# A change to a kernel

A Trainium2 kernel in raw Bass. Each change is traced through the code before it is run; then its result is given, and at the end why.

## The inputs

From the reference program:

~~~python
kernel_name = 'mk_conv_seq_d2_conv_nchw128_r4_8f1e76'
~~~

The reference program's inputs, by name, type and shape:

~~~text
x: float32 [8, 32, 32, 32]
L0_conv_ln1_g: float32 [32]
L0_conv_ln1_b: float32 [32]
L0_conv_scale: float32 [1]
L0_conv_q1: float32 [32, 32, 1, 1]
L0_conv_q3: float32 [32, 32, 3, 3]
L0_conv_k1: float32 [32, 32, 1, 1]
L0_conv_k3: float32 [32, 32, 3, 3]
L0_conv_v1: float32 [32, 32, 1, 1]
L0_conv_v3: float32 [32, 32, 3, 3]
L0_conv_o_w: float32 [32, 32, 1, 1]
L0_conv_ln2_g: float32 [32]
L0_conv_ln2_b: float32 [32]
L0_conv_g1: float32 [64, 32, 1, 1]
L0_conv_g3: float32 [64, 64, 3, 3]
L0_conv_i1: float32 [64, 32, 1, 1]
L0_conv_i3: float32 [64, 64, 3, 3]
L0_conv_r1: float32 [32, 64, 1, 1]
L1_conv_conv1_w: float32 [32, 32, 3, 3]
L1_conv_conv1_b: float32 [32]
L1_conv_conv2_w: float32 [32, 32, 3, 3]
L1_conv_conv2_b: float32 [32]
L1_conv_mask_w: float32 [32, 32, 3, 3]
L1_conv_mask_b: float32 [32]
L1_conv_q_w: float32 [32, 32, 1, 1]
L1_conv_q_b: float32 [32]
L1_conv_k_w: float32 [32, 32, 1, 1]
L1_conv_k_b: float32 [32]
L1_conv_v_w: float32 [32, 32, 1, 1]
L1_conv_v_b: float32 [32]
~~~

## The kernel

This version passes the check below. Parts that the changes do not touch are left out, as marked.

~~~python
from contextlib import ExitStack
import concourse.bass as bass
from concourse import mybir
F32 = mybir.dt.float32
BF16 = mybir.dt.bfloat16
ALU = mybir.AluOpType
ACT = mybir.ActivationFunctionType
AX = mybir.AxisListType
P = 128
B, C, H, W = 8, 32, 32, 32
PAIRS = B // 2
R = P // C
RH = H // R
BLK = RH * W
PW = W + 2
PLANE = (H + 2) * W
D = 4
EC = 64
# ... lines 19 to 21 left out
TH, TW = 4, 8
KH, KW = TH + 2, TW + 2
KEYS = KH * KW
TA, TB = RH // TH, W // TW
UNITS = 2 * TA * TB
UPB = UNITS // 2
KSLOT = 64
GI_BANKS = (1, 2, 0, 3)
K_EQ, K_HEAD, K_SELJ, K_AVG, K_ID, K_WIN = 0, 32, 160, 164, 292, 420
K_END = K_WIN + UPB * KEYS
V_BC1, V_BC2, V_BM, V_BQ, V_BK, V_BV, V_SCALE, V_LN, V_OW = 0, 1, 2, 3, 4, 5, 6, 7, 7 + 4 * W
V_END = V_OW + D * C
WD = W // D
SLOTS = D + 3
I_MEAN, I_SHIFT, I_MOMENT, I_WAIT, I_BLOCK_VAR, I_VAR, I_RSTD = range(7)
class Signal:
    def __init__(self, sem, per_pair, start):
        counts = [per_pair] * PAIRS if isinstance(per_pair, int) else per_pair
        self.sem, self.counts, self.start = sem, counts, start
# ... lines 41 to 43 left out
    def before(self, pair):
        return self.at(pair, 0)
    def done(self, pair):
        return self.at(pair, self.counts[pair])
def build(nc, x, shape_consts, vectors, w1_qkv, w3_qkv, w1_gi, w3_gi, conv_w, l1_qkv, r1_t, out):
    with ExitStack() as ctx:
        def sb(name, shape, dt=F32):
            return ctx.enter_context(nc.sbuf_tensor(name, shape, dt))
# ... lines 52 to 54 left out
        def signal(name, per_pair, start=0):
            signals.append(Signal(sem(name), per_pair, start))
            return signals[-1]
        ps = ctx.enter_context(nc.psum_tensor("ps", [P, 8, BANK], F32))
        kc = sb("kc", [P, K_END])
        vec = sb("vec", [P, V_END])
# ... lines 61 to 79 left out
        out_s = [sb(f"out_s_{n}", [P, 2, BLK]) for n in (1, 2)]
# ... lines 81 to 90 left out
        ln_s = [sb(f"ln_s_{n}", [P, 4, 2 * RH]) for n in (1, 2)]
        qk_t = sb("qk_t", [P, 2, BANK])
        v4 = sb("v4", [P, 2, BLK])
        sc_m = sb("sc_m", [P, 2 * D, C])
        sc_d = sb("sc_d", [P, 2 * D])
        sm = sb("sm", [P, 4, 2 * D])
        mix_p = sb("mix_p", [P, 2, D, C])
        mix_s = sb("mix_s", [P, 2, C])
        mix = sb("mix", [P, 2, R, C])
        gate = sb("gate", [P, 2, BANK])
        gi = sb("gi", [P, 2, BANK])
        hn = sb("hn", [P, 2, BLK])
        hc = sb("hc", [P, 2, BLK])
        st6 = sb("st6", [P, 2, 6])
        st = sb("st", [P, 2, 2])
        inorm_v = sb("inorm_v", [P, 7, 2])
        th = sb("th", [P, 2 * BLK])
        msk = [sb(f"msk_{n}", [P, 2 * BLK]) for n in (1, 2)]
        omm = [sb(f"omm_{n}", [P, 2 * BLK]) for n in (1, 2)]
        xm = sb("xm", [P, 2, RH + 2, PW])
        q_rows = sb("q_rows", [P, UNITS, TH * TW])
        k_h = sb("k_h", [P, 2, RH + 2, PW])
        xw = sb("xw", [P, UNITS, KEYS])
        v_t = sb("v_t", [P, UNITS // 2, P])
        prob = sb("prob", [P, UNITS, KSLOT])
        wsm = sb("wsm", [P, 3, UNITS])
        p_t = sb("p_t", [P, UNITS // 2 * R, 2, TH * TW])
        out1 = sb("out1", [P, 2 * BLK])
        res = [sb(f"res_{n}", [P, 2 * BLK]) for n in (1, 2)]
        pv = sb("pv", [P, 2 * BLK])
        dif = sb("dif", [P, 2 * BLK])
        table_in = sb("table_in", [P, 1])
        busy = sb("busy", [P, BANK], BF16)
        s_consts, s_vec = sem("shape_consts_loaded"), sem("vectors_loaded")
        s_w_qkv, s_w_gi = sem("qkv_weights_loaded"), sem("gate_info_weights_loaded")
        s_diag, s_x0 = sem("other_weights_loaded"), sem("first_image_loaded")
        s_zero, s_zero_bd, s_late = sem("planes_cleared"), sem("weights_cleared"), sem("window_buffers_cleared")
        s_fold, s_wready = sem("folds_in_psum"), sem("constants_prepared")
        s_busy = sem("busy_operand_set")
        copies = [{"dve": [(3, r) for r in range(R)] + [(0, r) for r in range(R)],
                   "act": [(1, 3)] + [(2, r) for r in range(R)],
                   "dma": [(1, r) for r in range(3)]} for _ in range(PAIRS)]
        image_copies = {"dve": [(3, r) for r in range(R)] + [(0, r) for r in range(R)],
                        "act": [(1, r) for r in range(1, R)] + [(2, r) for r in range(R)],
                        "dma": [(1, 0)]}
        copies[1] = {"dve": [(3, r) for r in range(R)] + [(0, 0), (0, 1)],
                     "act": [(1, 2), (1, 3)] + [(2, r) for r in range(R)],
# ... lines 138 to 142 left out
        later = [0] + [1] * (PAIRS - 1)
# ... lines 144 to 146 left out
        first = [1] + [0] * (PAIRS - 1)
# ... lines 148 to 174 left out
        g_c1_sb = signal("conv1_in_sbuf", 1)
        g_in = signal("inorm_steps", 7)
        g_avg = signal("inorm_averages", 2, start=1)
        g_inr = signal("inorm_rstd", 1)
        g_act = signal("conv1_centered", 1, start=1)
        g_win = signal("weights_scaled", 2)
        g_sc = signal("act_scaled", 1)
        g_lr = signal("lrelu_done", 1, start=1)
        g_mk = signal("mask_in_psum", 1)
        g_c2 = signal("conv2_in_psum", 1, start=1)
        g_th = signal("tanh_done", 1)
        g_xm = signal("masked_steps", 2, start=1)
        g_halo = signal("halo_copied", 32)
        g_q = signal("q_in_psum", 1)
        g_k = signal("k_in_psum", 1)
        g_v = signal("v_in_psum", 1, start=1)
        g_q_sb = signal("q_in_sbuf", 1)
        g_k_sb = signal("k_in_sbuf", 2)
        g_v_sb = signal("v_in_sbuf", 2)
        g_s = signal("sims_in_psum", 2, start=1)
# ... lines 195 to 202 stand in the diff
        g_res = signal("residual_steps", 3, start=1)
        g_fin = signal("final_steps", 2, start=1)
        g_out = signal("out_stored", 16, start=1)
        block = ctx.enter_context(nc.Block())
        x_dram, out_dram = [t.rearrange("n p m -> p n m") for t in (x, out)]
        def is_first(pair):
            return pair == 0
        def conv1_bank(early):
            return 0 if early else 4
        def average_bank(early):
            return 2 if early else 5
        def mask_bank(early):
            return 3 if early else 6
        def conv2_bank(early):
            return 6 if early else 7
        def q_bank(early):
            return 0 if early else 4
        def sims_bank(early):
            return 2 if early else 5
        def values_banks(early):
            return (1, 0) if early else (7, 4)
        def flat(t):
            return t.rearrange("p i m -> p (i m)")
# ... lines 226 to 235 left out
        def slot_planes(pair, s, r, images=slice(0, 2)):
# ... lines 237 to 258 left out
        def _(sp):
            def load(dst, loaded, pair):
                sp.dma_start(flat(dst[:, :, :]).unsqueeze(1), x_dram[:, bass.ts(pair, 1), :])\
# ... lines 262 to 264 left out
            sp.dma_start(vec[:, :], vectors).then_inc(s_vec, 16)
# ... lines 266 to 292 left out
            def store(pair):
                sp.wait_ge(g_fin.sem, g_fin.done(pair))
                sp.dma_start(out_dram[:, bass.ts(pair, 1), :], flat(out_s[pair % 2][:, :, :]).unsqueeze(1))\
                  .then_inc(g_out.sem, 16)
# ... lines 297 to 309 left out
            def step(pair, norm):
                if norm:
                    load_norm(pair + 3)
                load_res(pair + 2)
                ln2_planes(pair + 1)
                halo(pair)
                if norm:
                    ln1_planes(pair + 3)
                else:
                    ln2_planes(pair + 2)
                store(pair)
            load_norm(1)
            sp.wait_ge(s_zero, Z_LN1)
            first_planes(0)
            first_planes(1)
            load_res(0)
            ln1_planes(1)
            load_norm(2)
            load_res(1)
            ln1_planes(2)
            step(0, True)
            step(PAIRS - 3, False)
            but_last, last = PAIRS - 2, PAIRS - 1
# ... lines 333 to 339 stand in the diff
            nc.gpsimd.memset(neg_half[:, :], -0.5).then_inc(s_zero, 1)
            nc.gpsimd.memset(ones[:, :], 1.0).then_inc(s_zero, 1)
            def clear(t, done=s_zero):
                nc.gpsimd.memset(t[:], 0.0).then_inc(done, 1)
            def first_rstd(i):
                g, rs, rows = g_im[i], g_im_rs[i], slice(RH * i, RH * i + RH)
                pool.wait_ge(g.sem, g.at(0, 5))
                nc.gpsimd.tensor_tensor(ln_s[0][:, 3, rows], ln_s[0][:, 2, rows], neg_half[:, rows], ALU.pow)\
                  .then_inc(rs.sem, 1)
            def rstd(n, pair):
                g, rs = g_ln[n], g_rs[n]
                pool.wait_ge(g.sem, g.at(pair, 5))
                nc.gpsimd.tensor_tensor(ln_s[n][:, 3, :], ln_s[n][:, 2, :], neg_half[:, :], ALU.pow)\
                  .then_inc(rs.sem, 1)
            def inorm_rstd(pair):
                pool.wait_ge(g_in.sem, g_in.at(pair, 7))
                nc.gpsimd.tensor_tensor(inorm_v[:, I_RSTD, :], inorm_v[:, I_VAR, :], neg_half[:, 0:2], ALU.pow)\
                  .then_inc(g_inr.sem, 1)
            def scaled_weights(pair):
                pool.wait_ge(g_inr.sem, g_inr.done(pair))
                pool.wait_ge(g_c2.sem, g_c2.before(pair))
# ... lines 361 to 365 left out
            def complement(pair):
                g = g_res
                pool.wait_ge(g_xm.sem, g_xm.at(pair, 1))
                if pair > 1:
                    pool.wait_ge(g_fin.sem, g_fin.done(pair - 2))
                nc.gpsimd.tensor_tensor(omm[pair % 2][:, :], ones[:, :], msk[pair % 2][:, :], ALU.subtract).then_inc(g.sem, 1)
            def residual(pair):
# ... lines 373 to 376 left out
                nc.gpsimd.tensor_tensor(dif[:, :], msk[pair % 2][:, :], out1[:, :], ALU.mult).then_inc(g.sem, 1)
                pool.wait_ge(g.sem, g.at(pair, 2))
                nc.gpsimd.tensor_tensor(res[pair % 2][:, :], dif[:, :], flat(x2[pair % 2][:, :, :]), ALU.add)\
                  .then_inc(g.sem, 1)
            def final(pair, behind):
                g = g_fin
                pool.wait_ge(g_pv_sb.sem, g_pv_sb.done(pair))
                pool.wait_ge(g_res.sem, g_res.done(behind))
                nc.gpsimd.tensor_tensor(dif[:, :], pv[:, :], omm[pair % 2][:, :], ALU.mult).then_inc(g.sem, 1)
                pool.wait_ge(g.sem, g.at(pair, 1))
                if pair > 1:
                    pool.wait_ge(g_out.sem, g_out.done(pair - 2))
                nc.gpsimd.tensor_tensor(flat(out_s[pair % 2][:, :, :]), dif[:, :], res[pair % 2][:, :], ALU.add)\
# ... lines 390 to 433 left out
            step(PAIRS - 3, False)
            but_last, last = PAIRS - 2, PAIRS - 1
# ... lines 436 to 444 left out
        def _(act):
# ... lines 446 to 461 left out
            def planes(name, src, dst, src_ready, reader, pair):
# ... lines 463 to 466 left out
                else:
                    act.wait_ge(reader.sem, reader.before(pair))
                    shift_copies(act_copy, src, dst, 1, (R - 1,))
                    shift_copies(act_copy, src, dst, 2, range(R)).then_inc(planes_by[name]["act"].sem, 1)
            def qk_t_evac(pair, i):
                act.wait_ge(g_qkt.sem, g_qkt.at(pair, i + 1))
                act.wait_ge(g_gram.sem, g_gram.before(pair))
                nc.scalar.activation(qk_t[:, i, :], ps[:, i, :], ACT.Copy).then_inc(g_qkt_sb.sem, 1)
            def v4_evac(pair):
                act.wait_ge(g_v4.sem, g_v4.done(pair))
                act.wait_ge(g_y.sem, g_y.before(pair))
                nc.scalar.activation(v4[:, :, :].rearrange("p i m -> p (i m)"), ps[:, 2, :], ACT.Copy)\
                  .then_inc(g_v4_sb.sem, 1)
            def load_exp_table():
                nc.scalar.activation(table_in[:, :], vec[:, V_SCALE:V_SCALE + 1], ACT.Exp)
# ... lines 482 to 484 left out
            def gelu(pair, i):
                act.wait_ge(g_i.sem, g_i.at(pair, 2 * i + 1))
                act.wait_ge(g_gi.sem, g_gi.before(pair))
# ... lines 488 to 495 left out
            def conv1_evac(pair, early=False):
                act.wait_ge(g_in.sem, g_in.at(pair, 1))
                act.wait_ge(g_act.sem, g_act.before(pair))
                nc.scalar.activation(hc[:, :, :].rearrange("p i m -> p (i m)"), ps[:, conv1_bank(early), :],
                                     ACT.Identity, bias=vec[:, V_BC1:V_BC1 + 1]).then_inc(g_c1_sb.sem, 1)
            def tanh_mask(pair, early=False):
                act.wait_ge(g_mk.sem, g_mk.done(pair))
                act.wait_ge(g_xm.sem, g_xm.before(pair))
                nc.scalar.activation(th[:, :], ps[:, mask_bank(early), :], ACT.Tanh, bias=half_bm[:, 0:1], scale=0.5)\
                  .then_inc(g_th.sem, 1)
            def out1_evac(pair, early=False):
                act.wait_ge(g_c2.sem, g_c2.done(pair))
                act.wait_ge(g_res.sem, g_res.before(pair))
                nc.scalar.activation(out1[:, :], ps[:, conv2_bank(early), :], ACT.Identity,
                                     bias=vec[:, V_BC2:V_BC2 + 1])\
                  .then_inc(g_o1.sem, 1)
            def q_evac(pair, early=False):
                act.wait_ge(g_q.sem, g_q.done(pair))
                act.wait_ge(g_s.sem, g_s.before(pair))
                nc.scalar.activation(q_rows[:, :, :].rearrange("p u m -> p (u m)"), ps[:, q_bank(early), :], ACT.Identity,
                                     bias=vec[:, V_BQ:V_BQ + 1]).then_inc(g_q_sb.sem, 1)
            def k_evac(pair, early=False):
                act.wait_ge(g_k.sem, g_k.done(pair))
                for i in range(2):
                    nc.scalar.activation(k_h[:, i, :, :].rearrange("p y x -> p (y x)"),
                                         ps[:, sims_bank(early) + i, 0:(RH + 2) * PW], ACT.Identity,
                                         bias=vec[:, V_BK:V_BK + 1]).then_inc(g_k_sb.sem, 1)
            def v_evac(pair, early=False):
                act.wait_ge(g_v.sem, g_v.done(pair))
                act.wait_ge(g_pv.sem, g_pv.before(pair))
                for h in range(2):
                    nc.scalar.activation(v_t[:, 4 * h:4 * h + 4, :].rearrange("p u m -> p (u m)"),
                                         ps[:, values_banks(early)[h], :], ACT.Copy).then_inc(g_v_sb.sem, 1)
            def key_windows(pair):
                act.wait_ge(g_halo.sem, g_halo.done(pair))
                act.wait_ge(g_v.sem, g_v.before(pair))
                for ia in range(2 * TA):
                    i, a = ia // TA, ia % TA
                    for b in range(TB):
                        ins = nc.scalar.activation(
                            xw[:, TB * ia + b, :].rearrange("p (y x) -> p y x", x=KW),
                            xm[:, i, TH * a:TH * a + KH, TW * b:TW * b + KW], ACT.Copy)
                    ins.then_inc(g_xw.sem, 1)
            def window_exp(pair):
                for h in range(2):
                    act.wait_ge(g_sm.sem, g_sm.at(pair, 2 * h + 2))
                    pr = prob[:, UPB * h:UPB * h + UPB, 0:KEYS]
                    nc.scalar.activation(pr, pr, ACT.Exp).then_inc(g_we.sem, 1)
            def probs_t(pair, early=False):
# ... lines 545 to 551 stand in the diff
                                             ACT.Copy).then_inc(g_t_sb.sem, 1)
            def pv_evac(pair):
                act.wait_ge(g_pv.sem, g_pv.done(pair))
                act.wait_ge(g_fin.sem, g_fin.before(pair))
                nc.scalar.activation(pv[:, :], ps[:, 5, :], ACT.Identity, bias=vec[:, V_BV:V_BV + 1])\
                  .then_inc(g_pv_sb.sem, 1)
            def ln1_planes(pair):
                planes("ln1", ln1_out, sh_ln1, g_ln[0], g_v4, pair)
            def ln2_planes(pair):
                ln2_copies(pair, ([(1, R - 1)] if is_first(pair) else []) + [(2, r) for r in range(R)], done=True)
            def x2_planes(pair):
                planes("x2", x2[pair % 2], sh_x2, g_x2, g_c1, pair)
            def in_planes(pair):
                planes("in", act_c, sh_in, g_lr, g_c2, pair)
            def step(pair, norm):
                load_exp_table()
                if is_first(pair):
                    ln2_copies(1, [(2, r) for r in range(3)])
                else:
                    squares(1, pair + 1)
# ... lines 572 to 584 left out
                out1_evac(pair)
# ... lines 586 to 632 left out
            step(0, True)
            step(PAIRS - 3, False)
            but_last, last = PAIRS - 2, PAIRS - 1
            gelu(last, 0)
            conv1_evac(but_last)
            in_planes(but_last)
            gelu(last, 1)
            load_exp_table()
            x2_planes(last)
            tanh_mask(but_last)
            out1_evac(but_last)
            conv1_evac(last, True)
            q_evac(but_last)
            k_evac(but_last)
            in_planes(last)
            key_windows(but_last)
            window_exp(but_last)
            tanh_mask(last, True)
            v_evac(but_last)
            q_evac(last, True)
# ... lines 653 to 663 stand in the diff
                nc.vector.memset(t[:], 0.0).then_inc(s_zero_bd, 1)
            nc.vector.memset(ln1_out[:, :, :, :], 0.0).then_inc(s_zero_bd, 1)
            nc.vector.memset(busy[:, :], 1.0).then_inc(s_busy, 1)
            def folded_qkv():
                dve.wait_ge(s_fold, 1)
                qk_f = ps[:, 0, 0:12 * C].rearrange("p (d m y o) -> p d m y o", d=2, m=2, o=C)
                for d in range(2):
                    nc.vector.tensor_copy(w_qk[:, :, d, :, :].rearrange("p y m o -> p m y o"), qk_f[:, d])\
                      .then_inc(s_wready, 1)
                nc.vector.tensor_copy(w_v[:, :, :], ps[:, 2, 0:3 * C].rearrange("p (y o) -> p y o", o=C))\
                  .then_inc(s_wready, 1)
            def other_constants():
                dve.wait_ge(s_fold, 2)
                gi_f = ps[0:3 * C, 6, 0:6 * EC].rearrange("p (m y o) -> p m y o", m=2, o=EC)
                nc.vector.tensor_copy(w_gi[:, :, :, :].rearrange("p y m o -> p m y o"), gi_f).then_inc(s_wready, 1)
                nc.vector.reciprocal(inv_scale[:, :], vec[:, V_SCALE:V_SCALE + 1]).then_inc(s_wready, 1)
                nc.vector.tensor_scalar(half_bm[:, :], vec[:, V_BM:V_BM + 1], 0.5, None, ALU.mult)\
                  .then_inc(s_wready, 1)
                dve.wait_ge(s_consts, 16)
                nc.vector.tensor_copy(ident_bf[:, :], kc[:, K_ID:K_ID + P]).then_inc(s_wready, 1)
# ... lines 684 to 688 left out
            def ln_per_row(n, k):
                return ln_s[n][:, k, :].unsqueeze(2).broadcast_to([P, 2 * RH, W])
            def ln_per_col(k):
                return vec[:, V_LN + W * k:V_LN + W * k + W].unsqueeze(1).broadcast_to([P, 2 * RH, W])
            def first_per_row(k, i):
                return ln_s[0][:, k, RH * i:RH * i + RH].unsqueeze(2).broadcast_to([P, RH, W])
            def first_per_col(k):
                return vec[:, V_LN + W * k:V_LN + W * k + W].unsqueeze(1).broadcast_to([P, RH, W])
# ... lines 697 to 704 left out
            def first_var(i):
# ... lines 706 to 709 left out
                nc.vector.tensor_scalar(ln_s[0][:, 2, rows], ln_s[0][:, 1, rows], 1.0 / W, EPS, ALU.mult, ALU.add)\
# ... lines 711 to 744 left out
            def ln_var(n, pair):
# ... lines 746 to 749 left out
                nc.vector.tensor_scalar(ln_s[n][:, 2, :], ln_s[n][:, 1, :], 1.0 / W, EPS, ALU.mult, ALU.add)\
# ... lines 751 to 777 left out
            def planes_read(name, pair):
                for engine, g in planes_by[name].items():
                    if engine != "dve":
                        dve.wait_ge(g.sem, g.before(pair))
            def planes(name, src, dst, src_ready, reader, pair):
# ... lines 783 to 786 left out
                else:
                    dve.wait_ge(reader.sem, reader.before(pair))
# ... lines 789 to 798 left out
            def per_image(col):
                return sm[:, 3, col:col + 2].unsqueeze(2).broadcast_to([P, 2, D])
            def head_scores(pair):
                g = g_score
                dve.wait_ge(g_gram.sem, g_gram.done(pair))
                eq = kc[:, K_EQ:K_EQ + C].unsqueeze(1).broadcast_to([P, 2 * D, C])
# ... lines 805 to 817 left out
            def head_mix(pair):
# ... lines 819 to 826 left out
                for i in range(2):
                    p_b = sm[:, 0, D * i:D * i + D].unsqueeze(2).broadcast_to([P, D, C])
                    ow = vec[:, V_OW:V_OW + D * C].rearrange("p (e o) -> p e o", o=C)
# ... lines 830 to 835 left out
                sel = kc[:, K_SELJ:K_SELJ + R].unsqueeze(2).broadcast_to([P, R, C])
                for i in range(2):
                    mul = nc.vector.tensor_tensor(mix[:, i, :, :], sel,
                                                  mix_s[:, i, :].unsqueeze(1).broadcast_to([P, R, C]), ALU.mult)
                mul.then_inc(g.sem, 1)
            def ln2_center(pair):
                dve.wait_ge(g_y.sem, g_y.done(pair))
                dve.wait_ge(g_x.sem, g_x.done(pair))
                nc.vector.tensor_tensor(flat(x1[pair % 2][:, :, :]), ps[:, 3, :], flat(x_res[:, :, :]), ALU.add)\
# ... lines 845 to 858 left out
            def gated(pair, i):
                dve.wait_ge(g_gelu.sem, g_gelu.at(pair, i + 1))
                dve.wait_ge(g_i.sem, g_i.at(pair, 2 * i + 2))
                dve.wait_ge(g_r1.sem, g_r1.before(pair))
                nc.vector.tensor_tensor(gi[:, i, :], ps[:, GI_BANKS[2 * i + 1], :],
                                        gate[:, i, :], ALU.mult).then_inc(g_gi.sem, 1)
            def x2_sum(pair):
# ... lines 866 to 869 left out
                nc.vector.tensor_tensor(flat(x2[pair % 2][:, :, :]), ps[:, 1, :], flat(x1[pair % 2][:, :, :]), ALU.add)\
                  .then_inc(g_x2.sem, 1)
            def inorm(pair, early=False):
                g = g_in
                dve.wait_ge(g_c1.sem, g_c1.done(pair))
                dve.wait_ge(g_avg.sem, g_avg.before(pair))
# ... lines 876 to 884 left out
                nc.vector.tensor_scalar(inorm_v[:, I_BLOCK_VAR, :], st[:, :, 1], EPS, None, ALU.add)\
                  .then_inc(g.sem, 1)
            def inorm_mean(pair, early=False):
# ... lines 888 to 892 left out
                nc.vector.tensor_scalar(inorm_v[:, I_MEAN, :], ps[:, average_bank(early), 0:2],
                                        vec[:, V_BC1:V_BC1 + 1], None, ALU.add)\
                  .then_inc(g.sem, 1)
                dve.wait_ge(g.sem, g.at(pair, 4))
                for i in range(2):
                    shift = inorm_v[:, I_SHIFT, i:i + 1]
                    ins = nc.vector.scalar_tensor_tensor(
                        out=inorm_v[:, I_MOMENT, i:i + 1], in0=shift, scalar=shift,
                        in1=inorm_v[:, I_BLOCK_VAR, i:i + 1], op0=ALU.mult, op1=ALU.add)
                ins.then_inc(g.sem, 1)
            def center(pair):
                dve.wait_ge(g_c1_sb.sem, g_c1_sb.done(pair))
                dve.wait_ge(g_in.sem, g_in.at(pair, 5))
                dve.wait_ge(g_lr.sem, g_lr.before(pair))
# ... lines 907 to 913 left out
            def lrelu(pair):
                dve.wait_ge(g_c2.sem, g_c2.before(pair))
                dve.wait_ge(g_act.sem, g_act.done(pair))
                planes_read("in", pair)
                nc.vector.scalar_tensor_tensor(out=flat(act_c[:, :, :]), in0=flat(hn[:, :, :]), scalar=SLOPE,
                                               in1=flat(hn[:, :, :]), op0=ALU.mult, op1=ALU.max)\
# ... lines 920 to 922 left out
            def scaled_act(pair):
                dve.wait_ge(g_inr.sem, g_inr.done(pair))
                dve.wait_ge(g_lr.sem, g_lr.done(pair))
                dve.wait_ge(g_xm.sem, g_xm.before(pair))
# ... lines 927 to 930 left out
            def masked(pair):
# ... lines 932 to 934 left out
                nc.vector.tensor_scalar(msk[pair % 2][:, :], th[:, :], 0.5, 0.5, ALU.mult, ALU.add)\
# ... lines 936 to 945 left out
            def window_softmax(pair, early=False):
                g = g_sm
                dve.wait_ge(g_t.sem, g_t.before(pair))
                for h in range(2):
                    units = slice(UPB * h, UPB * h + UPB)
                    sims = ps[:, sims_bank(early) + h, 0:UPB * KEYS].rearrange("p (u k) -> p u k", k=KEYS)
                    dve.wait_ge(g_s.sem, g_s.at(pair, h + 1))
                    nc.vector.reduce_max(wsm[:, 0, units], sims, AX.X).then_inc(g.sem, 1)
                    dve.wait_ge(g.sem, g.at(pair, 2 * h + 1))
                    nc.vector.tensor_tensor(prob[:, units, 0:KEYS], sims, wsm[:, 0, units].unsqueeze(2)
                                            .broadcast_to([P, UPB, KEYS]), ALU.subtract).then_inc(g.sem, 1)
            def window_probs(pair):
                g = g_sm
                for h in range(2):
                    units = slice(UPB * h, UPB * h + UPB)
                    dve.wait_ge(g_we.sem, g_we.at(pair, h + 1))
                    nc.vector.reduce_sum(wsm[:, 1, units], prob[:, units, 0:KEYS], AX.X).then_inc(g.sem, 1)
                    dve.wait_ge(g.sem, g.at(pair, 3 * h + 5))
                    nc.vector.reciprocal(wsm[:, 2, units], wsm[:, 1, units]).then_inc(g.sem, 1)
                    dve.wait_ge(g.sem, g.at(pair, 3 * h + 6))
# ... lines 966 to 988 stand in the diff
                planes("x2", x2[pair % 2], sh_x2, g_x2, g_c1, pair)
            def step(pair, norm):
                if not is_first(pair):
                    ln2_center(pair + 1)
                    ln_var(1, pair + 1)
                inorm(pair)
                inorm_mean(pair)
                center(pair)
                variance(pair)
                lrelu(pair)
                in_planes(pair)
                head_scores(pair + 2)
                if is_first(pair):
                    ln2_copies(1, [(0, 3)], done=True)
                else:
                    ln2_apply(pair + 1)
                scaled_act(pair)
                head_max(pair + 2)
                masked(pair)
                head_mix(pair + 2)
# ... lines 1009 to 1069 left out
            step(PAIRS - 3, False)
            but_last, last = PAIRS - 2, PAIRS - 1
            inorm(but_last)
            inorm_mean(but_last)
            center(but_last)
            variance(but_last)
            lrelu(but_last)
            in_planes(but_last)
            gated(last, 0)
            scaled_act(but_last)
            gated(last, 1)
            x2_all(last)
            masked(but_last)
            inorm(last, True)
            inorm_mean(last, True)
            center(last)
            variance(last, True)
            lrelu(last)
            in_planes(last)
            scaled_act(last)
# ... lines 1090 to 1098 stand in the diff
            pe.wait_ge(s_w_qkv, 32)
            pe.wait_ge(s_zero_bd, 4)
            for d in range(2):
                for m in range(2):
                    for s in range(3):
                        at, q = 3 * C * (2 * d + m), C * (s + d)
                        nc.tensor.matmul(ps[q:q + C, 0, at:at + 3 * C], w1a[:, C * m:C * m + C],
                                         w3a[:, s, m, :], start=True, stop=True)
            for s in range(3):
                mm = nc.tensor.matmul(ps[C * s:C * s + C, 2, 0:3 * C], w1a[:, 2 * C:3 * C], w3a[:, s, 2, :],
                                      start=True, stop=True)
            mm.then_inc(s_fold, 1)
            pe.wait_ge(s_w_gi, 32)
            for m in range(2):
                for s in range(3):
                    mm = nc.tensor.matmul(ps[C * s:C * s + C, 6, 3 * EC * m:3 * EC * m + 3 * EC],
                                          w1b[:, C * m:C * m + C], w3b[:, s, m, :], start=True, stop=True)
            mm.then_inc(s_fold, 1)
            def stay_busy(n, bank, at=0):
                for _ in range(n):
                    nc.tensor.matmul(ps[:, bank, at:BANK], busy[:, 0:P], busy[:, 0:BANK - at],
                                     start=True, stop=True)
            def block_conv(planes, bank, weight):
                for dy in range(3):
                    for r in range(R):
                        mm = nc.tensor.matmul(ps[C * r:C * r + C, bank, :], weight(dy),
                                              plane(planes)[:, :, RH * r + dy:RH * r + dy + RH, 0:W],
                                              start=(dy == 0), stop=(dy == 2))
                return mm
# ... lines 1128 to 1133 left out
            def qk(pair, i, halves=(0, 1)):
# ... lines 1135 to 1138 left out
                if i == 1 and not is_first(pair):
                    pe.wait_ge(g_x2.sem, g_x2.before(pair - 1))
                for h in halves:
                    for d in range(0, D, 2):
                        to = ps[:, i, 2 * P * h:2 * P * h + 2 * P]\
                            .rearrange("p (m d c) -> p d m c", m=2, d=D)[:, d:d + 2, :, :]
                        for dy in range(3):
                            y = H // 2 * h + dy
                            mm = nc.tensor.matmul(to, sh_ln1[pair % 2][:, d, i, WD * y:WD * y + P],
                                                  w_qk[:, dy, :, :, :].rearrange("p d m c -> p (d m c)"),
                                                  start=(dy == 0), stop=(dy == 2), skip_group_check=True)
                if 1 in halves:
                    mm.then_inc(g_qkt.sem, 1)
            def v_by_head(pair, rows=range(3)):
                for dy in rows:
                    for d in range(D):
                        mm = nc.tensor.matmul(ps[C * d:C * d + C, 2, :], w_v[:, dy, :],
                                              sh_ln1[pair % 2][:, d, :, WD * dy:WD * dy + WD * H],
                                              start=(dy == 0), stop=(dy == 2))
                if 2 in rows:
                    mm.then_inc(g_v4.sem, 1)
            def gram(pair):
                if not is_first(pair):
                    pe.wait_ge(g_x1.sem, g_x1.done(pair - 1))
                for i in range(2):
                    pe.wait_ge(g_qkt_sb.sem, g_qkt_sb.at(pair, i + 1))
                    t = qk_t[:, i, :].rearrange("p (h m k) -> p h m k", h=2, m=2)
                    for h in range(2):
                        mm = nc.tensor.matmul(ps[:, 3, P * i:P * i + P], t[:, h, 1, :], t[:, h, 0, :],
                                              start=(h == 0), stop=(h == 1))
                mm.then_inc(g_gram.sem, 1)
# ... lines 1170 to 1173 left out
            def attn_out(pair):
                pe.wait_ge(g_score.sem, g_score.done(pair))
                pe.wait_ge(g_v4_sb.sem, g_v4_sb.done(pair))
                for i in range(2):
                    mm = nc.tensor.matmul(ps[:, 3, BLK * i:BLK * i + BLK],
                                          mix[:, i, :, :].rearrange("p j o -> p (j o)"), v4[:, i, :],
                                          start=True, stop=True)
                mm.then_inc(g_y.sem, 1)
# ... lines 1182 to 1185 left out
            def gate_info(pair, n, rows=range(3)):
                xs = plane(sh_ln2[pair % 2])
                for dy in rows:
                    for h in range(2):
                        y = H // 2 * h + dy
                        mm = nc.tensor.matmul(ps[EC * h:EC * h + EC, GI_BANKS[n], :], w_gi[:, dy, n % 2, :],
                                              xs[:, n // 2, y:y + H // 2, 0:W], start=(dy == 0), stop=(dy == 2))
                if 2 in rows:
                    mm.then_inc(g_i.sem, 1)
            def reduce_1(pair):
                pe.wait_ge(g_gi.sem, g_gi.done(pair))
                for r in range(R):
                    mm = nc.tensor.matmul(ps[C * r:C * r + C, 1, :], w_r1[:, r // 2, :],
                                          gi[:, :, BLK * (r % 2):BLK * (r % 2) + BLK], start=True, stop=True)
                mm.then_inc(g_r1.sem, 1)
            def conv1(pair, early=False):
                if not early:
                    pe.wait_ge(g_t_sb.sem, g_t_sb.before(pair))
                planes_ready("x2", pair)
                block_conv(sh_x2, conv1_bank(early), lambda dy: w_conv[:, 0, dy, :]).then_inc(g_c1.sem, 1)
            def average_mean(pair, early=False):
                avg = kc[:, K_AVG:K_AVG + P]
                pe.wait_ge(g_in.sem, g_in.at(pair, 2))
                if not early:
                    pe.wait_ge(g_pv_sb.sem, g_pv_sb.before(pair))
# ... lines 1211 to 1216 left out
            def refine_conv(k, bank, images):
                for i in images:
                    for dy in range(3):
                        for r in range(R):
                            mm = nc.tensor.matmul(ps[C * r:C * r + C, bank, BLK * i:BLK * i + BLK],
# ... lines 1222 to 1224 left out
                return mm
            def mask_conv(pair, early=False, images=(0, 1)):
                planes_ready("in", pair)
                pe.wait_ge(g_win.sem, g_win.done(pair))
                mm = refine_conv(1, mask_bank(early), images)
                if 1 in images:
                    mm.then_inc(g_mk.sem, 1)
            def conv2(pair, early=False, images=(0, 1)):
                mm = refine_conv(0, conv2_bank(early), images)
                if 1 in images:
                    mm.then_inc(g_c2.sem, 1)
            def window_q(pair, early=False):
                pe.wait_ge(g_xm.sem, g_xm.done(pair))
                for ia in range(2 * TA):
                    i, a = ia // TA, ia % TA
                    rhs = xm[:, i, 1 + TH * a:1 + TH * a + TH, 1:1 + W]\
                        .rearrange("p y (b x) -> p b y x", x=TW)
                    mm = nc.tensor.matmul(ps[:, q_bank(early), P * ia:P * ia + P], w_bd[:, 0, :], rhs, start=True, stop=True)
                mm.then_inc(g_q.sem, 1)
            def window_k(pair, early=False, busy_for=0):
                if not early:
                    pe.wait_ge(g_pv_sb.sem, g_pv_sb.before(pair))
                    stay_busy(busy_for, 5)
# ... lines 1248 to 1250 left out
                for i in range(2):
                    mm = nc.tensor.matmul(ps[:, sims_bank(early) + i, 0:(RH + 2) * PW], w_bd[:, 1, :],
                                          xm[:, i, :, :].rearrange("p y x -> p (y x)"), start=True, stop=True)
                mm.then_inc(g_k.sem, 1)
            def window_v(pair, early=False):
                if not early:
                    pe.wait_ge(g_o1.sem, g_o1.done(pair))
                pe.wait_ge(g_q_sb.sem, g_q_sb.done(pair))
                pe.wait_ge(g_xw.sem, g_xw.done(pair))
                for u in range(UNITS):
                    half, t = u % 2, u // 2
                    mm = nc.tensor.matmul(ps[KSLOT * half:KSLOT * half + KEYS, values_banks(early)[t // 4],
                                             P * (t % 4):P * (t % 4) + P],
                                          xw[:, u, :], w_bd[:, 2, :], start=True, stop=True)
                mm.then_inc(g_v.sem, 1)
            def window_scores(pair, early=False):
                pe.wait_ge(g_q_sb.sem, g_q_sb.done(pair))
                pe.wait_ge(g_k_sb.sem, g_k_sb.done(pair))
                for bank in range(2):
                    nc.tensor.matmul(ps[:, sims_bank(early) + bank, 0:UPB * KEYS], ident_bf[:, :], win_bf[:, :],
                                     start=True, stop=False, skip_group_check=True)
                    for n in range(UPB):
                        u = UPB * bank + n
                        i, a, b = u // (TA * TB), u // TB % TA, u % TB
                        for r in range(R):
                            rows = slice(C * r, C * r + C)
                            mm = nc.tensor.matmul(ps[rows, sims_bank(early) + bank, KEYS * n:KEYS * n + KEYS],
                                                  q_rows[rows, u, :],
# ... lines 1279 to 1286 stand in the diff
                    mm = nc.tensor.transpose(ps[:, values_banks(early)[t // 4], P * (t % 4):P * (t % 4) + P],
                                             prob[:, 2 * t:2 * t + 2, :].rearrange("p u k -> p (u k)"),
                                             kc[:, K_ID:K_ID + P])
                    if t % 4 == 3:
# ... lines 1291 to 1297 stand in the diff
                    for r in range(R):
                        o = ps[C * r:C * r + C, sims_bank(early), :]\
                            .rearrange("p (i a y b x) -> p i a b y x", i=2, a=TA, b=TB, x=TW)
                        mm = nc.tensor.matmul(o[:, i, a, b:b + 2, :, :], v_t[:, t, C * r:C * r + C],
                                              p_t[:, R * t + r, :, :].rearrange("p h m -> p (h m)"),
                                              start=True, stop=True)
                mm.then_inc(g_pv.sem, 1)
            def step(pair, norm):
                if not is_first(pair):
                    attn_out(pair + 1)
                qk(pair + 2, 0)
                conv1(pair)
                average_mean(pair)
                qk(pair + 2, 1, (0,))
                average_var(pair)
                qk(pair + 2, 1, (1,))
                gram(pair + 2)
                v_by_head(pair + 2)
                mask_conv(pair)
                by_head(pair + 2)
                conv2(pair)
                front_read(pair + 2)
                if norm:
                    planes_ready("ln2", pair + 1)
                    gate_info(pair + 1, 0, (0,))
                else:
                    stay_busy(4, 5)
# ... lines 1325 to 1336 left out
                window_v(pair)
# ... lines 1338 to 1341 left out
                probs_transposed(pair)
                if norm:
                    stay_busy(4, 6)
# ... lines 1345 to 1348 left out
            stay_busy(12, 5)
            pe.wait_ge(g_im[0].sem, g_im[0].done(0))
            stay_busy(5, 5)
# ... lines 1352 to 1359 left out
            stay_busy(8, 5)
            attn_out(0)
            stay_busy(5, 5)
# ... lines 1363 to 1367 left out
            stay_busy(2, 5)
# ... lines 1369 to 1379 left out
            stay_busy(7, 5)
# ... lines 1381 to 1383 left out
            step(PAIRS - 3, False)
            but_last, last = PAIRS - 2, PAIRS - 1
# ... lines 1386 to 1388 left out
            window_out(PAIRS - 3)
# ... lines 1390 to 1393 left out
            average_var(but_last)
            gate_info(last, 1, (2,))
            gate_info(last, 2)
            gate_info(last, 3)
            mask_conv(but_last, images=(0,))
            reduce_1(last)
            mask_conv(but_last, images=(1,))
            conv2(but_last)
            conv1(last, True)
            window_q(but_last)
            average_mean(last, True)
            window_k(but_last)
            average_var(last, True)
            window_scores(but_last)
            stay_busy(3, 1)
            mask_conv(last, True)
            window_v(but_last)
            window_q(last, True)
            pe.wait_ge(g_sm.sem, g_sm.at(but_last, 4))
            conv2(last, True, images=(0,))
# ... lines 1414 to 1425 stand in the diff
    p = np.arange(P)
    c = np.zeros((P, K_END), np.float32)
    c[:, K_EQ:K_EQ + C] = p[:, None] % C == np.arange(C)
    c[:, K_HEAD:K_HEAD + P] = (p[:, None] // C == p // C) & (p[:, None] % C // D == p % C // D)
    c[:, K_SELJ:K_SELJ + R] = p[:, None] % D == np.arange(R)
    c[:, K_AVG:K_AVG + P] = (p[:, None] % C == p % C) / R
    c[:, K_ID:K_ID + P] = np.eye(P)
    y, x = p[:, None] % (TH * TW) // TW, p[:, None] % TW
    ky, kx = np.arange(KEYS) // KW, np.arange(KEYS) % KW
    near = (ky >= y) & (ky <= y + 2) & (kx >= x) & (kx <= x + 2)
    c[:, K_WIN:K_END] = np.tile(np.where(near, 0.0, -1e30), (1, UPB))
    return c
def kernel(**inputs):
    import numpy as np
    import concourse.bacc as bacc
    from concourse.bass_utils import run_bass_kernel_spmd
    a = {k: np.asarray(v) for k, v in inputs.items()}
    L0 = {k[8:]: v for k, v in a.items() if k.startswith("L0_conv_")}
    L1 = {k[8:]: v for k, v in a.items() if k.startswith("L1_conv_")}
    def by_partition(v):
# ... lines 1446 to 1452 left out
    arrays = {
        "x": a["x"].reshape(PAIRS, 2, C, R, BLK).transpose(0, 3, 2, 1, 4).reshape(PAIRS, P, 2 * BLK),
# ... lines 1455 to 1475 left out
    args.append(nc.dram_tensor("out_x", (PAIRS, P, 2 * BLK), F32, kind="ExternalOutput").ap())
    build(nc, *args)
    out = run_bass_kernel_spmd(nc, [feed], core_ids=[0]).results[0]["out_x"]
    return out.reshape(PAIRS, R, C, 2, BLK).transpose(0, 3, 2, 1, 4).reshape(B, C, H, W)
~~~

## The check

Each version is built for the chip and then run in the instruction-level simulator with its race detector on. The run must end, and the outputs must be finite and agree with the reference within bounds. A version can fail by a data race, a semaphore race, a deadlock, NaN or inf, wrong values, a read of memory that it has not written, or a refusal by the build. The simulator fills memory that was never written with NaN and refuses most reads of bytes that still belong to an earlier tile.

## Change 1, to the kernel above

~~~diff
--- before.py
+++ after.py
@@ -195,8 +195,9 @@
         g_sm = signal("window_softmax_steps", 10)
         g_we = signal("window_exp", 2)
         g_t = signal("probs_t_in_psum", 2, start=1)
-        g_t_sb = signal("probs_t_in_sbuf", [4] * (PAIRS - 1) + [2], start=1)
-        g_t_dve = signal("last_probs_t_in_sbuf", [0] * (PAIRS - 1) + [2])
+        g_t_sb = signal("probs_t_in_sbuf", [4] * (PAIRS - 2) + [2, 2], start=1)
+        g_t_dve = signal("last_probs_t_in_sbuf", [0] * (PAIRS - 2) + [2, 2])
+        g_last = signal("last_final_steps", [0] * (PAIRS - 1) + [2])
         g_pv_sb = signal("window_out_in_sbuf", 1, start=1)
         g_pv = signal("window_out_in_psum", 1, start=1)
         g_o1 = signal("out1_in_sbuf", 1)
@@ -333,7 +334,6 @@
             halo(but_last)
             halo(last)
             store(but_last)
-            store(last)
             sp.wait_ge(g_out.sem, g_out.done(last))
         @block.gpsimd
         def _(pool):
@@ -545,7 +545,7 @@
                 act.wait_ge(g_pv.sem, g_pv.before(pair))
                 for t in range(2):
                     act.wait_ge(g_t.sem, g_t.at(pair, t + 1))
-                    for h in range(1 if early else 2):
+                    for h in range(1 if pair > 1 else 2):
                         rows = slice(KSLOT * h, KSLOT * h + KSLOT)
                         nc.scalar.activation(p_t[rows, 4 * R * t:4 * R * t + 4 * R, h, :],
                                              ps[rows, values_banks(early)[t], :].rearrange("p (q m) -> p q m", m=TH * TW),
@@ -653,11 +653,14 @@
             k_evac(last, True)
             key_windows(last)
             probs_t(but_last)
-            out1_evac(last, True)
             window_exp(last)
             v_evac(last, True)
+            out1_evac(last, True)
             pv_evac(but_last)
             probs_t(last, True)
+            act.wait_ge(g_last.sem, g_last.done(last))
+            act.dma_start(out_dram[:, bass.ts(last, 1), :], flat(out_s[last % 2][:, :, :]).unsqueeze(1))\
+               .then_inc(g_out.sem, 16)
         @block.vector
         def _(dve):
             for t in (w_bd, w_r1, ps[:, 0, 0:12 * C], ps[:, 2, 0:3 * C]):
@@ -966,23 +969,22 @@
                     nc.vector.tensor_tensor(prob[:, units, 0:KEYS], prob[:, units, 0:KEYS], wsm[:, 2, units]
                                             .unsqueeze(2).broadcast_to([P, UPB, KEYS]), ALU.mult)\
                       .then_inc(g.sem, 1)
-            def last_probs_t(pair):
+            def last_probs_t(pair, early):
                 dve.wait_ge(g_pv.sem, g_pv.before(pair))
                 for t in range(2):
                     dve.wait_ge(g_t.sem, g_t.at(pair, t + 1))
                     nc.vector.tensor_copy(p_t[KSLOT:P, 4 * R * t:4 * R * t + 4 * R, 1, :],
-                                          ps[KSLOT:P, values_banks(True)[t], :].rearrange("p (q m) -> p q m", m=TH * TW))\
+                                          ps[KSLOT:P, values_banks(early)[t], :].rearrange("p (q m) -> p q m", m=TH * TW))\
                       .then_inc(g_t_dve.sem, 1)
             def final(pair):
-                g = g_fin
-                dve.wait_ge(g_fin.sem, g_fin.before(pair))
+                g = g_last
                 dve.wait_ge(g_res.sem, g_res.done(pair))
                 dve.wait_ge(g_pv.sem, g_pv.done(pair))
-                nc.vector.scalar_tensor_tensor(out=dif[:, :], in0=ps[:, sims_bank(True), :], scalar=vec[:, V_BV:V_BV + 1],
+                nc.vector.scalar_tensor_tensor(out=th[:, :], in0=ps[:, sims_bank(True), :], scalar=vec[:, V_BV:V_BV + 1],
                                                in1=omm[pair % 2][:, :], op0=ALU.add, op1=ALU.mult).then_inc(g.sem, 1)
                 dve.wait_ge(g.sem, g.at(pair, 1))
                 dve.wait_ge(g_out.sem, g_out.done(pair - 2))
-                nc.vector.tensor_tensor(flat(out_s[pair % 2][:, :, :]), dif[:, :], res[pair % 2][:, :], ALU.add)\
+                nc.vector.tensor_tensor(flat(out_s[pair % 2][:, :, :]), th[:, :], res[pair % 2][:, :], ALU.add)\
                   .then_inc(g.sem, 1)
             def x2_all(pair):
                 x2_sum(pair)
@@ -1090,9 +1092,10 @@
             window_softmax(but_last)
             masked(last)
             window_probs(but_last)
+            last_probs_t(but_last, False)
             window_softmax(last, True)
             window_probs(last)
-            last_probs_t(last)
+            last_probs_t(last, True)
             final(last)
         @block.tensor
         def _(pe):
@@ -1279,8 +1282,8 @@
                                                   k_h[rows, i, TH * a:TH * a + KH, TW * b:TW * b + KW],
                                                   start=False, stop=(n == UPB - 1), skip_group_check=True)
                     mm.then_inc(g_s.sem, 1)
-            def probs_transposed(pair, early=False):
-                for t in range(UNITS // 2):
+            def probs_transposed(pair, early=False, pieces=range(UNITS // 2)):
+                for t in pieces:
                     if t % 4 == 0:
                         pe.wait_ge(g_v_sb.sem, g_v_sb.at(pair, t // 4 + 1))
                         pe.wait_ge(g_sm.sem, g_sm.at(pair, 3 * (t // 4) + 7))
@@ -1291,7 +1294,7 @@
                         mm.then_inc(g_t.sem, 1)
             def window_out(pair, early=False):
                 pe.wait_ge(g_t_sb.sem, g_t_sb.done(pair))
-                if early:
+                if pair > 1:
                     pe.wait_ge(g_t_dve.sem, g_t_dve.done(pair))
                 for t in range(UNITS // 2):
                     i, a, b = t // (TA * TB // 2), t // (TB // 2) % TA, 2 * (t % (TB // 2))
@@ -1414,12 +1417,12 @@
             window_k(last, True)
             probs_transposed(but_last)
             window_scores(last, True)
+            window_v(last, True)
             conv2(last, True, images=(1,))
-            window_v(last, True)
+            probs_transposed(last, True, range(4))
             window_out(but_last)
-            stay_busy(6, 7)
-            probs_transposed(last, True)
-            stay_busy(7, 7)
+            probs_transposed(last, True, range(4, 8))
+            stay_busy(3, 7)
             window_out(last, True)
 def shape_constants():
     import numpy as np
~~~

### Trace

1. Hunks in the diff's order.
 - Signals: `g_t_sb` counts become [4,4,2,2] and `g_t_dve` becomes [0,0,2,2] (PAIRS = 4, last = 3, but_last = 2). A new `g_last` has [0,0,0,2].
 - SP: `store(last)` is dropped; the closing wait on `g_out.done(last)` stays.
 - ACT `probs_t`: h runs over one half for every pair > 1, not only for early.
 - ACT tail: `out1_evac(last, True)` moves behind `window_exp(last)` and `v_evac(last, True)`. A wait on `g_last` and an ACT-issued DMA from `out_s[1]` are added.
 - DVE: `last_probs_t` takes `early` (banks 7, 4 or 1, 0). `final` signals `g_last`, uses `th` for `dif`, and loses its wait on `g_fin.before`.
 - DVE tail: `last_probs_t(but_last, False)` is added before `window_softmax(last, True)`.
 - PE: `probs_transposed` takes `pieces`; `window_out` waits on `g_t_dve` for pair > 1.
 - PE tail: `window_v(last)` comes before conv2 image 1, pieces 0 to 3 of the last transposes come before `window_out(but_last)`, pieces 4 to 7 after it. Busy matmuls are cut.

2. Do the new counts match the increments? For pairs 0 and 1, `range(1 if pair > 1 else 2)` gives two halves for each t in 0, 1, so 4. For pairs 2 and 3 it gives 1 half times 2, so 2. DVE gives `g_t_dve` 2 for pair 2 and 2 for pair 3. `window_out` waits on both for pairs 2 and 3. The counts agree.

3. Does the split of `p_t` for but_last cover the bytes and the banks? ACT writes rows 0 to 63 with h = 0; DVE writes rows 64 to 127 with h = 1. The source is `values_banks(False)[t]`, banks 7 and 4, the banks that `probs_transposed(but_last)` writes. Both engines may read one bank together, but in rows 0..63 against 64..127, which are different quadrants; the Trainium skill's PSUM page says such accesses may overlap. The writes of rows and h are those of the old ACT loop. `dve.wait_ge(g_pv.sem, g_pv.before(pair))` protects `p_t` from the reader of pair 1. Closed.

4. Can the added DVE call stall the DVE queue? It stands after `window_probs(but_last)` and waits on `g_t.at(2, 1)` and `g_t.at(2, 2)`, which `probs_transposed(but_last)` raises. That PE call waits on `g_v_sb` of pair 2 and on `g_sm.at(2, 7)` and `g_sm.at(2, 10)`, the latter raised by `window_probs(but_last)` just before. ACT runs `v_evac(but_last)` earlier in its list. On PE it precedes `window_scores(last, True)`, so nothing of the last softmax is needed. This place runs through.

5. Does `final` lose protection without `g_fin.before`? That wait kept `dif` apart from Pool's `final(but_last)`. The new code does not touch `dif`. The bytes of `th` were last written by `tanh_mask(last)` and read by `masked(last)`. `g_res.done(3)` includes `complement(3)`, which waits on `g_xm.at(3, 1)`, the msk step that reads `th`. The second operation waits on `g_last.at(3, 1)`. The two DVE instructions each have at most one PSUM input (bank 2). `out_s[1]` is guarded by `g_out.done(1)`. Lines 936 to 945 of `masked` are left out, so a later reader of `th` there cannot be excluded in print.

6. The ACT store: `act.wait_ge(g_last.sem, g_last.done(last))` needs 2, both raised by `final`. The DMA leaves from ACT, which the skill's DMA page lists as an HWDGE issuer. It raises `g_out` by 16 beside SP's `store(but_last)`. The only remaining wait after both is the total on SP, which needs every increment; the DVE wait on `g_out.done(1)` precedes the ACT store through `g_last`. Closed.

7. Early `window_v(last, True)`: banks 1 and 0. Bank 0 held q, whose evacuation is awaited by `pe.wait_ge(g_q_sb.sem, g_q_sb.done(pair))`. The `xw` operand is awaited through `g_xw`, raised by `key_windows(last)`, which stands before `probs_t(but_last)` on ACT. It can issue; `g_v` for pair 3 then rises.

8. Now the split transposes. PE order after it: conv2 image 1, `probs_transposed(last, True, range(4))`, `window_out(but_last)`, pieces 4 to 7. On the first trip t = 0, so `t % 4 == 0` and PE executes `pe.wait_ge(g_v_sb.sem, g_v_sb.at(pair, t // 4 + 1))`, that is `g_v_sb.at(3, 1)`. Who raises it? Only `v_evac(last, True)` on ACT, whose h = 0 activation is the seventh increment of that signal.

9. What does `v_evac(last)` need? `act.wait_ge(g_v.sem, g_v.done(pair))` is met by step 7. Next is `act.wait_ge(g_pv.sem, g_pv.before(pair))`, that is `g_pv.at(3, 0)`: the windows of pairs 0, 1 and 2 have been accumulated. The third `g_pv` increment is the `mm.then_inc(g_pv.sem, 1)` at the end of `window_out(but_last)`.

10. Could `before(3)` mean less than pair 2, through `start=1`, whose arithmetic in lines 41 to 43 is left out? `v_t` is one buffer, `sb("v_t", [P, UNITS // 2, P])`, read by `window_out` and overwritten by the next `v_evac`, and `hc` with `g_act.before(pair)` follows the same pattern with `start=1`. Where a lag of two is meant with `g_out` and `g_fin`, which also have `start=1`, the code writes `done(pair - 2)` itself. So `before(3)` covers pair 2; a smaller value would leave `v_t` unprotected in the passing code.

11. Does another increment or order break the circle? `window_out(but_last)` is behind the blocked wait in the same PE instruction stream, and the wait is in that stream, so the sequencer does not reach it. The matmul that raises `g_pv` is never issued. In the old order `window_out(but_last)` stood before `probs_transposed(last, True)`, so `g_pv` rose first. The circle is PE waiting on `g_v_sb`, ACT waiting on `g_pv`, and `g_pv` due from PE.

12. The rest, briefly. ACT sits at `v_evac(last)`, so `out1_evac(last)`, `pv_evac(but_last)` and `probs_t(last)` never run. Pool's `residual` lacks `out1`, and SP's closing wait never reaches its total. The moved `out1_evac` alone forms no cycle, since conv2 image 1 stands before the blocked point.

13. Weighing: steps 2 to 7 close, and no race was found that comes before the end section. The circle of steps 8 to 11 rests on fixed queue order on two engines and holds on every schedule. The forecast is a hang in the tail of the last pair, with PE and ACT waiting on each other.

Verdict before the run: it deadlocks (chance of passing: 3 in 100).

### Result

The version deadlocked.

~~~text
DeadlockException: Deadlock detected!
simulate(): machine quiescent with 7 timeline(s) still parked — deadlock:
  Core 0: PE waits for ACT, ACT waits for PE.
  Core 0: PE is stuck at I-2671 (EventSemaphore, just before kernel.py:1290): v_in_sbuf (Sem177) is 6 and must be >= 7. ACT I-689 (Activation, kernel.py:527) would add 1, but ACT is stuck at it; 1 more instruction would add to it.
  Core 0: ACT is stuck at I-689 (Activation, kernel.py:527): window_out_in_psum (Sem186) is 3 and must be >= 4. PE I-2709 (Matmult, kernel.py:1304) would add 1, but comes 37 instructions after I-2671, where PE is stuck; 1 more instruction would add to it.
  Core 0: PL is stuck at I-275 (EventSemaphore, just before kernel.py:377): out1_in_sbuf (Sem187) is 3 and must be >= 4. ACT I-693 (Activation, kernel.py:509) would add 1, but comes 3 instructions after I-689, where ACT is stuck.
  Core 0: DVE is stuck at I-1429 (EventSemaphore, just before kernel.py:976): window_out_in_psum (Sem186) is 3 and must be >= 4. PE I-2709 (Matmult, kernel.py:1304) would add 1, but comes 37 instructions after I-2671, where PE is stuck; 1 more instruction would add to it.
  Core 0: SP is stuck at I-170 (DMACopy, kernel.py:296): final_steps (Sem189) is 5 and must be >= 7. PL I-281 (TensorTensor, kernel.py:385) would add 1, but comes 4 instructions after I-275, where PL is stuck; 1 more instruction would add to it.
~~~

## Trying a fix

Steps 8 to 11 found it: PE at `v_in_sbuf` 6 of 7 is `g_v_sb.at(3, 1)`, ACT at `window_out_in_psum` 3 of 4 is `g_pv.before(3)`. `window_out(but_last)` must come before every piece of the last transposes, because both pairs share `v_t`.

~~~diff
--- before.py
+++ after.py
@@ -1420,6 +1420,6 @@
             window_v(last, True)
             conv2(last, True, images=(1,))
+            window_out(but_last)
             probs_transposed(last, True, range(4))
-            window_out(but_last)
             probs_transposed(last, True, range(4, 8))
             stay_busy(3, 7)
~~~

`window_out(but_last)` needs only pair 2's `g_t_sb` and `g_t_dve`, raised before ACT and DVE reach their waits on `g_pv.before(3)`. Its last matmul then frees `v_evac(last, True)`. Banks and counts stay. The remaining risk is the hidden tail: `th` in `final`, and `g_out` raised from both SP and ACT. The ACT store follows DVE's wait on `g_out.done(1)`, so its increment comes after those that earlier waits counted. A pass is likely. Chance of passing: 86 in 100.

The patched version passed the check.

The pass confirms that no other fault the check sees lay behind the cycle; the patched version was not run on a chip. The patch cures the fault but gives up the first four transposes ahead of `window_out(but_last)`, leaving the two `pieces` calls adjacent. "must come before every piece" holds only with one `v_t`: a second buffer, with `v_evac`'s wait moved to the reader two pairs back, is another place to mend.

## Why change 1 failed

The rule comes from the code and the first run: a wait is never met when the increment it needs depends, directly or through waits on other engines, on an instruction queued behind the wait on its own engine. The same `v_evac` wait stood in the passing kernel, where `window_out(but_last)` preceded the last transposes. A chip would hang too (not run): the Trainium skill's page on debugging hangs names unsatisfiable semaphore waits as a cause.

The trace in hindsight. The forecast was right, and steps 8 to 11 decided it.

Step 10 rested on left-out lines 41 to 43 and argued from the single `v_t` buffer; the message settles it, since the required 4 is the start plus three windows. Step 12's consequences hold: Pool lacks `out1_in_sbuf`, though SP is parked already in `store(but_last)`, before its closing wait. Step 4 is borne out: DVE got past the added call and is stuck in a later wait. Step 5's remark on unseen lines of `masked` could not be settled by the deadlocked run; the patched version ran `final` to its end, and the check reported no race on `th`.

To carry over. When work is moved earlier in one engine's queue, follow each of its waits through the other engines, and see whether any wait on the way needs an instruction now queued behind the moved work. The refill of a single buffer, which waits on the buffer's last reader, is one such wait.
